# Start-up load order and queues, PSUM banks of the early hidden-state transposes, and placement of the in-place down-weight sums

A Trainium2 kernel in raw Bass for eight cores, reviewed for correctness before it was run.

## The reference

~~~python
import numpy as np
import jax
import jax.numpy as jnp
def _softmax(x, axis=-1):
    return jax.nn.softmax(x, axis=axis)
def _gelu(x):
    return jax.nn.gelu(x, approximate=True)
def _silu(x):
    return jax.nn.silu(x)
def _sigmoid(x):
    return jax.nn.sigmoid(x)
def _layernorm(x, axis=-1, eps=1e-5):
    m = jnp.mean(x, axis=axis, keepdims=True)
    v = jnp.var(x, axis=axis, keepdims=True)
    return (x - m) / jnp.sqrt(v + eps)
def _scatter_add(tgt, idx, src, axis=0):
    return tgt.at[idx].add(src)
def _segment_sum(src, seg, n):
    return jax.ops.segment_sum(src, seg, n)
kernel_name = 'mk_seq_preln_d1_jaxref_1024_ed2715'
def setup_inputs(seed: int = 0):
    np.random.seed(seed)
    _w = jnp.asarray
    def _L0_attn_setup():
        import jax, jax.numpy as jnp
        import numpy as np
        B, S, E, H = (2, 2048, 1024, 16)
        D = E // H
        key = jax.random.key(seed)
        ks = jax.random.split(key, 8)
        hidden_states = jax.random.normal(ks[0], (B, S, E), dtype=jnp.float32)
        Wq = jax.random.normal(ks[1], (E, E), dtype=jnp.float32) * 0.02
        Wk = jax.random.normal(ks[2], (E, E), dtype=jnp.float32) * 0.02
        Wv = jax.random.normal(ks[3], (E, E), dtype=jnp.float32) * 0.02
        bq = jnp.zeros((E,), jnp.float32)
        bk = jnp.zeros((E,), jnp.float32)
        bv = jnp.zeros((E,), jnp.float32)
        eye = jnp.eye(E, dtype=jnp.float32)
        Wfq = eye + jax.random.normal(ks[4], (E, E), dtype=jnp.float32) * 0.02
        Wfk = eye + jax.random.normal(ks[5], (E, E), dtype=jnp.float32) * 0.02
        bfq = jnp.zeros((E,), jnp.float32)
        bfk = jnp.zeros((E,), jnp.float32)
        return dict(hidden_states=hidden_states, Wq=Wq, bq=bq, Wk=Wk, bk=bk, Wv=Wv, bv=bv, Wfq=Wfq, bfq=bfq, Wfk=Wfk, bfk=bfk)
    _L0_attn_in = _L0_attn_setup()
    def _L0_ffn_setup():
        import jax, jax.numpy as jnp
        import numpy as np
        HIDDEN = 1024
        INNER = 4096
        def _weight_quant(w):
            scale = 1.0 / jnp.clip(jnp.mean(jnp.abs(w)), 1e-05)
            wq = jnp.clip(jnp.round(w * scale), -1.0, 1.0) / scale
            return w + jax.lax.stop_gradient(wq - w)
        def _act_quant(x):
            scale = 127.0 / jnp.clip(jnp.max(jnp.abs(x), axis=-1, keepdims=True), 1e-05)
            xq = jnp.clip(jnp.round(x * scale), -128.0, 127.0) / scale
            return x + jax.lax.stop_gradient(xq - x)
        def _bitlinear(x, w):
            return jnp.einsum('bsi,oi->bso', _act_quant(x), _weight_quant(w))
        key = jax.random.key(seed)
        k0, k1, k2, k3 = jax.random.split(key, 4)
        x = jax.random.normal(k0, (4, 2048, HIDDEN), dtype=jnp.float32)
        w_gate = jax.random.normal(k1, (INNER, HIDDEN), dtype=jnp.float32) / np.sqrt(HIDDEN)
        w_up = jax.random.normal(k2, (INNER, HIDDEN), dtype=jnp.float32) / np.sqrt(HIDDEN)
        w_down = jax.random.normal(k3, (HIDDEN, INNER), dtype=jnp.float32) / np.sqrt(INNER)
        return {'x': x, 'w_gate': w_gate, 'w_up': w_up, 'w_down': w_down}
    _L0_ffn_in = _L0_ffn_setup()
    _d = {
        "L0_attn_hidden_states": _L0_attn_in["hidden_states"],
        "L0_attn_Wq": _L0_attn_in["Wq"],
        "L0_attn_bq": _L0_attn_in["bq"],
        "L0_attn_Wk": _L0_attn_in["Wk"],
        "L0_attn_bk": _L0_attn_in["bk"],
        "L0_attn_Wv": _L0_attn_in["Wv"],
        "L0_attn_bv": _L0_attn_in["bv"],
        "L0_attn_Wfq": _L0_attn_in["Wfq"],
        "L0_attn_bfq": _L0_attn_in["bfq"],
        "L0_attn_Wfk": _L0_attn_in["Wfk"],
        "L0_attn_bfk": _L0_attn_in["bfk"],
        "L0_ffn_w_gate": _L0_ffn_in["w_gate"],
        "L0_ffn_w_up": _L0_ffn_in["w_up"],
        "L0_ffn_w_down": _L0_ffn_in["w_down"],
    }
    _x0 = _d["L0_attn_hidden_states"]
    _d["L0_attn_hidden_states"] = jax.random.normal(jax.random.fold_in(jax.random.key(seed), 1), (4, 4096, 1024), dtype=_x0.dtype)
    del _x0
    return _d
def reference(L0_attn_hidden_states, L0_attn_Wq, L0_attn_bq, L0_attn_Wk, L0_attn_bk, L0_attn_Wv, L0_attn_bv, L0_attn_Wfq, L0_attn_bfq, L0_attn_Wfk, L0_attn_bfk, L0_ffn_w_gate, L0_ffn_w_up, L0_ffn_w_down):
    def _L0_attn_ref(hidden_states, Wq, bq, Wk, bk, Wv, bv, Wfq, bfq, Wfk, bfk):
        import jax, jax.numpy as jnp
        import numpy as np
        B, S, E, H = (2, 2048, 1024, 16)
        D = E // H
        b, s, e = hidden_states.shape
        d = e // H
        q = jax.nn.softmax((hidden_states @ Wq.T + bq) @ Wfq.T + bfq, axis=-1)
        k = jax.nn.softmax((hidden_states @ Wk.T + bk) @ Wfk.T + bfk, axis=-1)
        v = hidden_states @ Wv.T + bv
        split = lambda t: t.reshape(b, s, H, d).transpose(0, 2, 1, 3)
        q, k, v = (split(q), split(k), split(v))
        scores = jnp.einsum('bhsd,bhtd->bhst', q, k)
        probs = scores / jnp.sum(scores, axis=-1, keepdims=True)
        ctx = jnp.einsum('bhst,bhtd->bhsd', probs, v)
        return ctx.transpose(0, 2, 1, 3).reshape(b, s, e)
    def _L0_ffn_ref(x, w_gate, w_up, w_down):
        import jax, jax.numpy as jnp
        import numpy as np
        HIDDEN = 1024
        INNER = 4096
        def _weight_quant(w):
            scale = 1.0 / jnp.clip(jnp.mean(jnp.abs(w)), 1e-05)
            wq = jnp.clip(jnp.round(w * scale), -1.0, 1.0) / scale
            return w + jax.lax.stop_gradient(wq - w)
        def _act_quant(x):
            scale = 127.0 / jnp.clip(jnp.max(jnp.abs(x), axis=-1, keepdims=True), 1e-05)
            xq = jnp.clip(jnp.round(x * scale), -128.0, 127.0) / scale
            return x + jax.lax.stop_gradient(xq - x)
        def _bitlinear(x, w):
            return jnp.einsum('bsi,oi->bso', _act_quant(x), _weight_quant(w))
        gate = jax.nn.silu(_bitlinear(x, w_gate))
        up = _bitlinear(x, w_up)
        return _bitlinear(gate * up, w_down)
    x = L0_attn_hidden_states
    x = x + _L0_attn_ref(_layernorm(x, axis=-1), L0_attn_Wq, L0_attn_bq, L0_attn_Wk, L0_attn_bk, L0_attn_Wv, L0_attn_bv, L0_attn_Wfq, L0_attn_bfq, L0_attn_Wfk, L0_attn_bfk)
    x = x + _L0_ffn_ref(_layernorm(x, axis=-1), L0_ffn_w_gate, L0_ffn_w_up, L0_ffn_w_down)
    return x
~~~

## The kernel before

This version passed the check below.

Parts that the change does not touch are left out, as marked.

~~~python
import numpy as np
import ml_dtypes
import concourse.bass as bass
import concourse.mybir as mybir
from concourse.bass_utils import run_bass_kernel_spmd
from contextlib import ExitStack
F32 = mybir.dt.float32
F16 = mybir.dt.float16
BF16 = mybir.dt.bfloat16
I32 = mybir.dt.int32
F8 = mybir.dt.float8e4
AX = mybir.AxisListType.X
ALU = mybir.AluOpType
ACTF = mybir.ActivationFunctionType
bfd = ml_dtypes.bfloat16
D = 1024
CH = D // 128
DI = 4096
NPAIR = 8
PSTR = 130
EPS = 1e-5
TQ = 16
TKV = 32
NQ = TQ * 128
ROUND32 = 12582912.0
ROUND16 = 1536.0
DEFER = 5
NE = 8
NWST = 4
NWF = 3
NP1 = 10
NRET = 3
NPRE = 3
LAG = 3
NXF = 6
PAIR0 = 2
NPT = 3
FIRST_D = (4, 4)
# ... lines 39 to 43 left out
class Program:
    COUNT = {"tensor": "cPE", "vector": "cDV", "scalar": "cAC",
# ... lines 46 to 51 left out
    def at(self, *name):
        if name not in self.tokens:
            self.tokens[name] = Token(name)
        return self.tokens[name]
    def put(self, eng, fn, after=(), done=None, sem=None):
        by = 16 if sem else 1
        sem = sem or (self.COUNT[eng] if done else None)
        if sem:
            self.count[sem] = self.count.get(sem, 0) + by
# ... lines 61 to 82 left out
def build_nc():
    nc = bass.Bass("TRN2", target_bir_lowering=False,
                   dynamic_dma_scratch_size=1024)
    P = Program()
    at = P.at
    def ext(name, shape, dt=F32):
        return nc.dram_tensor(name, shape, dt, kind="ExternalInput")
# ... lines 90 to 96 left out
    y_out = nc.dram_tensor("y", [NQ, D], F32, kind="ExternalOutput")
    s_eq = nc.dram_tensor("s_eq", [TQ * D, 128], BF16, kind="Internal")
    s_hq = nc.dram_tensor("s_hq", [2 * DI, 128], BF16, kind="Internal")
# ... lines 100 to 113 left out
    rJK = rSM + 2304
    identb = sb("identb", 128, BF16, rSM)
    identh = sb("identh", 128, F16, rSM + 256)
    ones = sb("ones", 128, F32, rSM + 512)
# ... lines 118 to 150 left out
    lg = sb("lg", 2 * D, F32, rLG)
    hqs = sb("hqs", DI, BF16, rLG)
    xTs = [sb(f"xT{k}", D, BF16, o) for k, o in enumerate(
        [rXT, rXT + 2048, rXT + 4096, rXT + 6144, rXT + 8192, rXT + 10240,
# ... lines 155 to 157 left out
    NEQ = len(eqs)
# ... lines 159 to 195 left out
    MORD = (3, 5, 4, 2, 1, 7, 6)
    M_L = {1: (0, 0), 2: (1, 0), 3: (0, 0), 4: (1, 1), 5: (0, 1), 6: (1, 0),
           7: (0, 1)}
    M_R = {1: wsum(0), 2: wd_q(0, 0), 3: wsum(1), 4: wsum(2), 5: wd_q(1, 1),
           6: wd_q(0, 1), 7: wd_q(1, 0)}
    M_W = {1: ("ws", 0, 7), 2: None, 3: ("ws", 1, 7), 4: ("ws", 2, 7),
           5: None, 6: ("ws", 3, 7), 7: ("ws", 4, 7)}
    M_E = {1: 3, 2: 2, 3: None, 4: None, 5: 1, 6: 5, 7: 4}
    M_C = {1: [(0, 0, 1), (1, 1, 1)], 2: [(1, 0, 1), (1, 1, -1)],
           3: [(0, 1, 1), (1, 1, 1)], 4: [(0, 0, 1), (1, 0, 1)],
           5: [(0, 0, -1), (0, 1, 1)], 6: [(1, 1, 1)], 7: [(0, 0, 1)]}
    M_LAST = {}
# ... lines 208 to 238 left out
    ps = st.enter_context(nc.psum_tensor("ps", [128, 4096], F32))
    AB = [ps[:, 0:1024], ps[:, 1024:2048]]
    G = [ps[:, 0:512], ps[:, 512:1024]]
    U = [ps[:, 1024:1536], ps[:, 1536:2048]]
    T = ps[:, 2048:2560]
    Tb, Th = T.bitcast(BF16), T.bitcast(F16)
    KB = [ps[:, 2560:3072], ps[:, 3072:3584], ps[:, 3584:4096]]
    def pe(fn, after=(), done=None):
        P.put("tensor", fn, after, done)
    def dv(fn, after=(), done=None):
        P.put("vector", fn, after, done)
    def ac(fn, after=(), done=None):
        P.put("scalar", fn, after, done)
    def gp(fn, after=(), done=None):
        P.put("gpsimd", fn, after, done)
    def sp(sem, out, in_, after=(), done=None):
        P.put("sync", lambda e: e.dma_start(out, in_), after, done, sem)
    def spt(sem, out, in_, after=(), done=None):
        P.put("sync", lambda e: e.dma_start(out, in_, transpose=True), after,
              done, sem)
    def acd(sem, out, in_, after=(), done=None):
        P.put("scalar", lambda e: e.dma_start(out, in_), after, done, sem)
    chunks = []
    wnat3 = wnat[...].rearrange("p (j d) -> p j d", d=D)
    def rows(name, j, dst):
        return (name, j, w_in[name].ap()[j * 128:(j + 1) * 128, :],
                lambda s: s, dst[:, j * D:(j + 1) * D])
    def block(b, h):
        return ("wk", 2 * b + h,
                w_in["wk"].ap()[h * 512:(h + 1) * 512,
                                b * 256:(b + 1) * 256]
                .rearrange("(j p) c -> p j c", p=128),
                lambda s: s.rearrange("p (j c) -> p j c", c=256),
                wnat3[:, 4 * h:4 * h + 4, b * 256:(b + 1) * 256])
    chunks += [rows("wvT", j, wv) for j in range(CH)]
    chunks += [rows("wfkT", j, wfT) for j in range(CH)]
    chunks += [block(b, h) for b in range(4) for h in range(2)]
    for j in range(CH):
        chunks += [rows("wq", j, wnat), rows("wfqT", j, wfT)]
    NV = 24
    chunk_id = {(c[0], c[1]): n for n, c in enumerate(chunks)}
    def cast_of(name, j):
        return at("cast", chunk_id[name, j])
    def slot_of(n):
        return stage[:, (n % 8) * D:(n % 8 + 1) * D]
    def load_chunk(n):
        name, j, src, view, _ = chunks[n]
        sp(f"dS{n % 8}", view(slot_of(n)), src,
           [at("cast", n - 8) if n >= 8 else None], ("chunk", n))
    def on_dve(n):
        return n >= 8 and (n % 2 == 0 if n < NV else n % 4 != 3)
    def cast_chunk(n, engs="va"):
        name, j, _, view, o_ = chunks[n]
        if ("v" if on_dve(n) else "a") not in engs:
            return
        i_ = view(slot_of(n))
        after = [at("chunk", n)]
        if n >= NV:
            after.append(at("BK"))
        if on_dve(n):
            dv(lambda e: e.tensor_copy(o_, i_), after, ("cast", n))
        else:
            ac(lambda e: e.activation(o_, i_, ACTF.Copy, bias=0.0, scale=1.0),
               after, ("cast", n))
    WI = [wg_in, wu_in, wd_in]
    def unit_src(w, u):
        if w < 2:
            c, h = u // 2, u % 2
            return WI[w].ap()[c * 128:(c + 1) * 128, h * 2048:(h + 1) * 2048]
        return wd_in.ap()[u * 256:(u + 1) * 256, :].rearrange(
            "(c p) i -> p c i", p=128)
    def unit_dst(w, u):
        return (wg8, wu8, wd8)[w][:, u * 2048:(u + 1) * 2048]
    kept = list(range(16 - NRET, 16))
    rest = list(range(16 - NRET))
    units = [(1, 1, u) for u in rest + kept] + [(1, 0, u) for u in rest]
    units += [(2, 1, u) for u in kept] + [(1, 0, u) for u in kept]
    own = [(2, 1, u) for u in rest] + [(2, 0, u) for u in kept + rest]
    for u in range(NP1):
        own[4 * u + 3:4 * u + 3] = [(1, 2, u)]
    units += own
    NA = len(units)
    units += [(1, 2, u) for u in range(NP1, 16)]
    units += [(2, 2, u) for u in kept + rest]
    unit_id = {k: n for n, k in enumerate(units)}
    cq_slot = {5 + m: m for m in range(9)}
    slot_len = [4 + (4 if i >= NE else 0) +
                (4 if i in cq_slot or TQ <= i < TKV - DEFER else 0)
                for i in range(TKV - 2)]
    slot_units = {i: [] for i in range(TKV)}
# ... lines 329 to 356 left out
    ready = {0: [at("CQ", 8)], 1: [at("cast", len(chunks) - 1),
                                   at("cast", len(chunks) - 2)]}
    def unit_load(n, put=None):
        ps_, w, u = units[n]
        dst = wslot(n)
# ... lines 362 to 365 left out
        if wslot_of[n] is None:
            if ps_ == 1:
                (put or sp)(f"dR{w}{u}", dst, unit_src(w, u), ready[w], ("wld", n))
            return
        (put or sp)(f"dW{wslot_of[n]}", dst, unit_src(w, u), [before[n]],
                    ("wld", n))
    def unit_gp(n):
# ... lines 373 to 431 left out
    def xsrc(i):
        t, src = (i, x_oth) if i < TQ else (i - TQ, x_own)
        return src.ap()[t * 128:(t + 1) * 128, :]
    slot_q = {i: i - TQ for i in range(TQ, TKV - DEFER)}
    late_q = list(range(TQ - DEFER, TQ))
    item_no = [0]
    bank_free = [at("VR", 0), at("VR", 1)]
    item_bank = {}
    def item(key, lhs, rhs, after, done, freed, bank=None):
        b = item_no[0] % 2 if bank is None else bank
        item_no[0] += 1
        item_bank[key] = b
# ... lines 444 to 460 left out
    def pe_xt4(i):
        for c in range(CH):
            pe(lambda e, c=c: e.transpose(
                bank4(i)[:, c * 128:(c + 1) * 128],
                xh[:, c * 128:(c + 1) * 128], identb[...]),
               [at("XH", i), at("ids")] if c == 0 else (),
               ("XT", i) if c == CH - 1 else None)
# ... lines 468 to 486 left out
    def brep_lhs(k):
        return lambda c: brep[:, k * D + c * 128:k * D + c * 128 + 128]
    t_free = [at("VR", 2)]
    def pe_xt(i):
        for c in range(CH):
            pe(lambda e, c=c: e.transpose(
                Tb[:, c * 128:(c + 1) * 128], xh[:, c * 128:(c + 1) * 128],
                identb[...]),
               [at("XH", i), at("ids"), t_free[0]] if c == 0 else (),
               ("XT", i) if c == CH - 1 else None)
        t_free[0] = at("XTe", i)
    def pe_kv(i):
        s = i % 2
        for pr in range(NPAIR):
            o = KB[pr // 3][:, PSTR * (pr % 3):PSTR * (pr % 3) + 129]
            pe(lambda e, pr=pr, o=o: e.matmul(
                o, ek[:, s * D + pr * 128:s * D + pr * 128 + 128],
# ... lines 504 to 512 left out
    def pe_v(i):
        item(("V", i), x_lhs(i), w_rhs(wv),
             [at("XTe", i)], ("V", i), at("VR" if i < NE else "VC", i))
    def pe_q(t, bank=None):
        item(("Q", t), x_lhs(TQ + t), w_rhs(wcq), [at("CQe", 7)], ("Q", t),
             at("TQ", t), bank)
    def pe_cq(m):
        if m < 8:
# ... lines 521 to 542 left out
    for i in range(TKV):
# ... lines 544 to 551 left out
        if i in mean_at:
            mean_pe(mean_at[i], t_free[0])
            t_free[0] = at("mean", mean_at[i])
        if i == TKV - 1:
            pe_q(late_q[0])
        elif i:
            pe_k(i + 1)
        if i >= NE:
            pe_kv(i)
        elif i:
            pe_kv(i - 1)
        if NE <= i + 2 < TKV:
            pe_xt(i + 2)
    pe_q(late_q[1])
    def pe_ctx(t, part, bank, free):
        prs = range(3 * part, min(3 * part + 3, NPAIR))
        for k, pr in enumerate(prs):
            pe(lambda e, k=k, pr=pr: e.matmul(
                bank[:, PSTR * k:PSTR * k + PSTR],
                eld[t % 2][:, pr * 128:pr * 128 + 128],
                kvs[:, pr * PSTR:pr * PSTR + PSTR],
                start=(k == 0), stop=(pr in (2, 5, 7))),
               [at("eld", t), at("kvs", 0), at("kvs", 2), free]
               if k == 0 else (),
               ("ctx", t, part) if pr in (2, 5, 7) else None)
    def pe_at(t):
        for c in range(CH):
            pe(lambda e, c=c: e.transpose(
                Th[:, c * 128:(c + 1) * 128], aq16[:, c * 128:(c + 1) * 128],
                identh[...]),
               [at("aq16", t), t_free[0]] if c == 0 else (),
               ("AT", t) if c == CH - 1 else None)
        t_free[0] = at("aqT", t)
    def pe_down(t, h):
        for c in range(32):
            b, o = hqT_at(t, c)
            pe(lambda e, c=c, b=b, o=o: e.matmul(
                KB[1 + h], b[:, o:o + 128],
                wd8[:, c * D + 512 * h:c * D + 512 * h + 512],
                start=(c == 0), stop=(c == 31)),
               [at("hqT", t, c // 16), at("unit", unit_id[2, 2, c // 2]),
                at("y", t - 1, h) if t else at("cm", LAG + 1, 1 + h)],
               ("down", t, h) if c == 31 else None)
    m_free = [at("y", 2 * PAIR0 - 1, 0), at("y", 2 * PAIR0 - 1, 1)]
    m_bank, m_no = {}, [0]
    def pe_m(p, m):
        k = m_no[0] % 2
        m_no[0] += 1
        m_bank[p, m] = KB[1 + k]
        a, r = M_L[m]
        l_ = hqT_half(2 * p + a, r)
        ts = (2 * p, 2 * p + 1) if m in (4, 2, 1, 7, 6) else (2 * p,)
        after = [m_free[k]] + [at("hqT", t, h) for t in ts for h in range(2)]
        after.append(at(*M_W[m]) if p == PAIR0 and M_W[m] else None)
        after.append(at("e", p, M_E[m], 1) if M_E[m] else None)
        for c in range(16):
            pe(lambda e, c=c: e.matmul(
                KB[1 + k], l_[:, c * 128:c * 128 + 128], M_R[m][:, c, :],
                start=(c == 0), stop=(c == 15)),
               after if c == 0 else (), ("M", p, m) if c == 15 else None)
        a, h, _ = M_C[m][-1]
        m_free[k] = at("yp", p, m, a, h)
    def pe_downs(t):
        for d in down_at(t):
            if d[0] == "D":
                pe_down(d[1], 0)
                pe_down(d[1], 1)
            else:
                for m in d[2]:
                    pe_m(d[1], m)
    for p in range(3):
        pe_ctx(0, p, KB[p], None)
    pe_q(late_q[2])
    pe_q(late_q[3], 0)
    pe_q(late_q[4], 1)
    pe_at(0)
    gfree = {0: [at("TQ", late_q[3])], 1: [at("TQ", late_q[3])]}
    ufree = {0: [at("TQ", late_q[4])], 1: [at("TQ", late_q[4])]}
    def hqe(t, g):
        return ("hqT", t, g // 2) if g % 2 else ("hqe", t, g)
    def pe_hqt(t, g):
        for c in range(CH):
            o = g * D + c * 128
            pe(lambda e, c=c, o=o: e.transpose(
                Tb[:, c * 128:(c + 1) * 128], hqs[:, o:o + 128], identb[...]),
               [at("hq", t, g), t_free[0]] if c == 0 else (),
               ("HT", t, g) if c == CH - 1 else None)
        t_free[0] = at(*hqe(t, g))
    def pe_half(t, oc, out, w8, after, done):
        a = aqT[:, (t % 2) * D:(t % 2 + 1) * D]
        for c in range(CH):
            pe(lambda e, c=c: e.matmul(
                out, a[:, c * 128:c * 128 + 128],
                w8[:, c * DI + 512 * oc:c * DI + 512 * oc + 512],
                start=(c == 0), stop=(c == CH - 1)),
               after if c == 0 else (), done if c == CH - 1 else None)
    WL = max(unit_id[2, w, u] for w in range(2) for u in range(16))
    def ctx_bank(t, part):
        return KB[part] if t <= LAG + 1 else (KB[0], T, KB[0])[part]
    for t in range(TQ):
        if 0 < t <= LAG:
            for k in range(3):
                pe_ctx(t + 1, k, KB[k], at("cm", t, 2) if k == 0 else None)
        for oc in range(8):
            b = oc % 2
            pe_half(t, oc, G[b], wg8,
                    gfree[b] + [at("aqT", t), at("unit", WL)], ("G", t, oc))
            pe_half(t, oc, U[b], wu8, ufree[b], ("U", t, oc))
            gfree[b], ufree[b] = [at("silu", t, oc)], [at("h", t, oc)]
            if t == 1 and oc == 1:
                mean_pe(2, t_free[0])
                t_free[0] = at("mean", 2)
            if oc == 0 and (t == 0 or LAG < t < TQ - 1):
                pe_ctx(t + 1, 0, KB[0], at("cm", t, 2))
                if t == 0:
                    pe_ctx(t + 1, 1, KB[1], None)
                    pe_ctx(t + 1, 2, KB[2], None)
                else:
                    pe_ctx(t + 1, 1, T, t_free[0])
                    t_free[0] = at("cm", t + 1, 1)
            if LAG < t < TQ - 1 and oc == 1:
                pe_ctx(t + 1, 2, KB[0], at("cm", t + 1, 0))
            if 0 < t <= NPT and 2 <= oc < 6:
                pe_hqt(t - 1, oc - 2)
            if t + 1 < TQ and oc == 6:
                pe_at(t + 1)
            if (t, oc) == FIRST_D:
                pe_down(0, 0)
                pe_down(0, 1)
        pe_downs(t)
    pe_downs(TQ)
    def load_x(i):
        s = i % 4
        sp(f"dX{s}", xr[:, s * D:(s + 1) * D], xsrc(i),
           [at("XH", i - 4) if i >= 4 else None], ("x", i))
    def load_bias(n, dst, done, after=()):
        sp("dC" + n, dst[...], b_in[n].ap().rearrange("(a d) -> a d", a=1)
           .broadcast_to([128, D]), after, done)
    sp("dC0", identb[...], id_b.ap())
    sp("dC0", identh[...], id_h.ap(), (), ("ids",))
    load_x(0)
    load_x(1)
    load_chunk(0)
    load_chunk(1)
    load_x(2)
    load_chunk(2)
    load_chunk(3)
    load_x(3)
    for n in range(4, 8):
        load_chunk(n)
    for i in range(4, NE):
        load_x(i)
    sp("dC2", b8[:, 0:CH], bk8.ap())
    sp("dC2", b8[:, CH:2 * CH], bq8.ap(), (), ("b8",))
    for n in range(8, NV):
        load_chunk(n)
    load_bias("bfk", bkc, ("bfk",))
    for n in range(4):
        unit_load(n)
    for n in range(NV, NV + 8):
        load_chunk(n)
    unit_load(4)
    def load_xf(t):
        if t < 4:
            free = at("XH", TKV - 4 + t)
        elif t < NXF:
            free = at("unit", last_x)
        else:
            free = at("yst", t - NXF)
        s = t % NXF
        sp(f"dX{s}" if s < 4 else f"dF{s}", xf(t), xsrc(TQ + t), [free],
           ("x2in", t))
    for i in range(TKV):
        if i < 2:
            for n in range(NV + 8 + 4 * i, NV + 12 + 4 * i):
                load_chunk(n)
        if i == NE:
            load_bias("bfq", bqc, ("bfq",), [at("VE", 7)])
            load_bias("bv", bvb, ("biases",), [at("VE", 5)])
        if 4 <= i < TKV - 4:
            load_x(i + 4)
        elif i >= TKV - 4:
            load_xf(i + 4 - TKV)
        for n in slot_units[i]:
            if n > 4 and wslot_of[n] is not None:
                unit_load(n)
# ... lines 738 to 742 left out
    def store_y(t):
        sp(f"dY{t % NXF}", y_out.ap()[t * 128:(t + 1) * 128, :], xf(t),
           [y_done(t, 0), y_done(t, 1)], ("yst", t))
    def hq_out(t):
# ... lines 747 to 751 left out
    def move_hq(t, h):
        r = s_hq.ap()[(t % 2) * DI + 2048 * h:(t % 2) * DI + 2048 * h + 2048, :]
        sp(f"dH{h}", r.rearrange("(c n) k -> n c k", n=128),
           hqs[:, 2048 * h:2048 * h + 2048].rearrange(
               "p (c k) -> p c k", k=128),
           [at("hq", t, 2 * h), at("hq", t, 2 * h + 1),
            at("hqT", t - 2, h) if t >= 2 else None], ("hst", t, h))
    def load_hq(t, h):
# ... lines 760 to 771 left out
    for t in range(TQ):
        if t + 2 < TQ:
            load_eld(t + 2)
        if t > NPT:
            hq_out(t - 1)
            hq_back(t - 1)
        if t > LAG:
            store_y(t - 1 - LAG)
        if NXF <= t + 2 < TQ:
            load_xf(t + 2)
    hq_out(TQ - 1)
    hq_back(TQ - 1)
    for t in range(TQ - 1 - LAG, TQ):
        store_y(t)
    P.put("sync", lambda e: e.nop(),
          [at("yst", t) for t in range(TQ - NXF, TQ)])
    def dv_stats(i):
        s = i % 4
        x = xr[:, s * D:(s + 1) * D]
# ... lines 791 to 794 left out
        dv(lambda e: e.bn_aggr(mv[:, 2 * s:2 * s + 2],
                               bnst[:, s * 12:s * 12 + 12]),
           [at("bn", i, 0), at("bn", i, 1)], ("mv", i))
    def ac_r(i):
        s = i % 4
        ac(lambda e: e.activation(
# ... lines 801 to 803 left out
        ac(lambda e: e.activation(
            rr[:, s:s + 1], lnv[:, s:s + 1], ACTF.Exp, bias=0.0,
            scale=-0.5), [at("lnv", i)], ("r", i))
    def dv_xh(i):
        s = i % 4
        dv(lambda e: e.tensor_scalar(
# ... lines 810 to 812 left out
    def dv_xte(i):
        b = bank4(i) if i < 4 else Tb
        dv(lambda e: e.tensor_copy(xT_of(i)[...], b),
           [at("XT", i)], ("XTe", i))
# ... lines 817 to 843 left out
               ("MQ", t))
    def dv_rz(i):
        s = i % 2
        dv(lambda e: e.reciprocal(rz[:, s:s + 1], zk[:, s:s + 1]),
           [at("EK", i)], ("rz", i))
    def dv_cqe(m):
        b = AB[item_bank[("CQ", m)]]
        if m < 8:
            dv(lambda e: e.tensor_copy(wcq[:, m * D:(m + 1) * D], b),
               [at("CQ", m), at("VE", m // 2)], ("CQe", m))
        else:
            dv(lambda e: e.tensor_tensor(bqc[...], bqc[...], b, op=ALU.add),
               [at("CQ", m), at("bfq")], ("CQe", m))
    def dv_brep(k):
        dv(lambda e: e.tensor_copy(
            brep[:, k * D:(k + 1) * D].rearrange("p (c m) -> p c m", m=128),
            b8[:, k * CH:(k + 1) * CH].rearrange("p (c m) -> p c m", m=1)
            .broadcast_to([128, CH, 128])), [at("b8")], ("brep", k))
    def evac(put, o, i_, after, done):
        if put == "v":
            dv(lambda e: e.tensor_copy(o, i_), after, done)
        else:
            ac(lambda e: e.activation(o, i_, ACTF.Copy, bias=0.0, scale=1.0),
               after, done)
    def v_raw(i):
        b = (ps[:, 1024 * i:1024 * i + 1024] if i < 4 else
             AB[item_bank[("V", i)]])
        evac("v" if i == 2 else "a", vraw(i), b, [at("V", i)], ("VR", i))
    def cke(m):
        evac("v" if m % 2 == 0 else "a", wck[:, m * D:(m + 1) * D],
             AB[item_bank[("CK", m)]], [at("CK", m)], ("CKe", m))
    def dv_in(i):
        dv_stats(i)
        ac_r(i)
        dv_xh(i)
    dv(lambda e: e.memset(ones[...], 1.0), (), ("ones",))
    dv(lambda e: e.memset(cst[:, 0:1], EPS))
    dv(lambda e: e.memset(cst[:, 1:2], -ROUND32))
    dv(lambda e: e.memset(kvs[...], 0.0), (), ("memset",))
    for i in range(2):
        dv_stats(i)
        ac_r(i)
    cast_chunk(0)
    cast_chunk(1)
    dv_xh(0)
    dv_xte(0)
    dv_xh(1)
    dv_stats(2)
    ac_r(2)
    cast_chunk(2)
    cast_chunk(3)
    dv_xte(1)
    dv_xh(2)
    dv_xte(2)
    dv_stats(3)
    ac_r(3)
    for n in range(4, 8):
        cast_chunk(n)
    dv_xh(3)
    dv_xte(3)
    for i in (4, 5):
        dv_stats(i)
        ac_r(i)
    dv_xh(4)
    for i in range(3):
        v_raw(i)
    dv_xte(4)
    v_raw(3)
    dv_xh(5)
    for i in range(5, NE):
        if i + 1 < NE:
            dv_stats(i + 1)
            ac_r(i + 1)
        dv_xte(i)
        if i + 1 < NE:
            dv_xh(i + 1)
        cast_chunk(2 * i - 2)
        cast_chunk(2 * i - 1)
        v_raw(i - 1)
    dv_brep(0)
    dv_brep(1)
    cast_chunk(14)
    cast_chunk(15)
    v_raw(NE - 1)
# ... lines 928 to 953 left out
    for i in range(TKV):
        dv_rz(i)
        if NE <= i + 2 < TKV:
            dv_xh(i + 2)
        if i < 4:
            for n in range(NV + 4 * i, NV + 4 * i + 4):
                if n not in (NV, NV + 1, NV + 2, NV + 4):
                    cast_chunk(n, "v")
        if NE <= i + 3 < TKV:
            dv_stats(i + 3)
        if i in mean_at:
            mean_dv1(mean_at[i])
# ... lines 966 to 975 left out
    dv_tq(late_q[0])
    def kvs_evac(put, name):
        banks = (0,) if name == 0 else (1, 2)
        for b in banks:
            npr = 3 if b < 2 else 2
            pv = KB[b][:, 0:npr * PSTR].rearrange("p (c k) -> p c k", k=PSTR)
            kv = kvs[:, 3 * b * PSTR:(3 * b + npr) * PSTR].rearrange(
                "p (c k) -> p c k", k=PSTR)
            for h in range(2):
                p0 = 64 * h
                put(kv[p0:p0 + 64, :, p0:p0 + 64],
                    pv[p0:p0 + 64, :, p0:p0 + 64], None)
                put(kv[p0:p0 + 64, :, 128 + h:129 + h],
                    pv[p0:p0 + 64, :, 128:129],
                    ("kvs", b) if h and b in (0, 2) else None)
# ... lines 991 to 993 left out
    dv_tq(late_q[1])
    def dv_ctx(t, part, bank):
        npr = 3 if part < 2 else 2
        r = rden[:, 6 * part:6 * part + 2 * npr]
        pv = bank[:, 0:npr * PSTR].rearrange("p (c k) -> p c k", k=PSTR)
        o = tmp[:, 384 * part:384 * part + npr * 128]
        x2 = xf(t, 384 * part, 384 * part + npr * 128)
# ... lines 1001 to 1003 left out
        dv(lambda e: e.tensor_tensor(
# ... lines 1005 to 1007 left out
            .broadcast_to([128, npr, 2, 64]), op=ALU.mult),
           [at("rden", t, part)], ("cm", t, part))
        dv(lambda e: e.tensor_tensor(x2, x2, o, op=ALU.add),
           [at("cm", t, part), at("xb", t)], ("x2", t, part))
    def rsqrt(y, t):
        v, q = nw[:, 0:1], nw[:, 1:2]
# ... lines 1014 to 1077 left out
    for p in range(3):
        dv_ctx(0, p, KB[p])
    dv_ln2a(0)
    dv_tq(late_q[2])
# ... lines 1082 to 1111 left out
    def dv_e(p, k):
# ... lines 1113 to 1123 left out
        for n in range(2):
            o_ = hqT_half(*o)[:, D * n:D * n + D]
            i_ = hqT_half(*i)[:, D * n:D * n + D]
            dv(lambda e, o_=o_, i_=i_: e.tensor_tensor(o_, o_, i_, op=op),
               after, ("e", p, k, n))
    def w_sum(put, k, j):
        o, x, y, op = [
            (wsum(0), wd_q(0, 0), wd_q(1, 1), ALU.add),
# ... lines 1132 to 1136 left out
        after = [at("unit", len(units) - 1)]
        if k > 2:
            after += [at("down", 2 * PAIR0 - 1, 1),
                      at("ws", (1, 2)[k - 3], 7)]
        put(lambda e: e.tensor_tensor(o[:, sl, :], x[:, sl, :], y[:, sl, :],
                                      op=op, saturate=False), after,
            ("ws", k, j))
    def dv_downs(t):
        for d in down_at(t):
            if d[0] == "D":
                l = ws_down[d[1]]
                for h in range(2):
                    for k, j in l[h * len(l) // 2:(h + 1) * len(l) // 2]:
                        w_sum(dv, k, j)
                    dv_y(d[1], h)
                continue
            p = d[1]
            for m in d[2]:
                if m == MORD[0]:
                    for k in (2 * p, 2 * p + 1):
                        dv_dsc(k)
                dv_yp(p, m)
                if m == 3:
                    dv_e(p, 2)
                    dv_e(p, 3)
                if m == 5:
                    dv_e(p, 4)
                if m == 2:
                    dv_e(p, 5)
    def dv_y(t, h):
        x2 = xf(t, 512 * h, 512 * h + 512)
        if h == 0:
            dv_dsc(t)
        dv(lambda e: e.scalar_tensor_tensor(
            x2, KB[1 + h], hsc[:, 8 * (t % 4) + 3:8 * (t % 4) + 4], x2,
            op0=ALU.mult, op1=ALU.add),
           [at("down", t, h), at("dsc", t)], ("y", t, h))
    def dv_hqe(t, g):
        b, o = hqT_at(t, 8 * g)
        dv(lambda e: e.tensor_copy(b[:, o:o + D], Tb),
           [at("HT", t, g), at("Q", TQ - 1), at("EQ", TQ - 2)] +
           [at("eqs", TQ - 1 - k) for k in range(NEQ)], hqe(t, g))
    def dv_h(t, oc):
        s, s2, k = 8 * (t % 2), 4 * (t % 2), oc // 2
        sl = silu[:, (oc % 2) * 512:(oc % 2) * 512 + 512]
        dv(lambda e: e.scalar_tensor_tensor(
            hmid[:, 512 * oc:512 * oc + 512], U[oc % 2], l2[:, s + 6:s + 7],
            sl, op0=ALU.mult, op1=ALU.mult),
           [at("U", t, oc), at("silu", t, oc), at("sgu", t, 1),
            at("hq", t - 1, k) if t else
            (at("EQ", late_q[2 * k - 2]) if k > 1 else None)],
           ("h", t, oc))
        if oc % 2:
            dv(lambda e: e.tensor_reduce(
                hmx[:, s2 + k:s2 + k + 1], hmid[:, D * k:D * k + D],
                axis=AX, op=ALU.max, apply_absolute_value=True),
               [at("h", t, oc), at("h", t, oc - 1)], ("hmx", t, k))
    def dv_hscale(t):
        s, s2 = 8 * (t % 4), 4 * (t % 2)
        dv(lambda e: e.tensor_reduce(hsc[:, s:s + 1], hmx[:, s2:s2 + 4],
                                     axis=AX, op=ALU.max),
           [at("hmx", t, 3)], ("hm", t))
        dv(lambda e: e.tensor_scalar(
            hsc[:, s + 1:s + 2], hsc[:, s:s + 1], EPS, 1.0 / 127.0,
            op0=ALU.max, op1=ALU.mult), [at("hm", t)], ("hc", t))
        dv(lambda e: e.reciprocal(hsc[:, s + 2:s + 3], hsc[:, s + 1:s + 2]),
           [at("hc", t)], ("hs", t))
    ws_dve = {(7, j): [(3, j)] for j in range(8)}
    ws_down = {1: [(1, j) for j in range(8)], 2: [(2, j) for j in range(4)],
               3: [(2, j) for j in range(4, 8)]}
    for t in range(TQ):
        if t == 1:
            mean_dv1(2)
        if 0 < t <= LAG:
            for k in range(3):
                dv_ctx(t + 1, k, ctx_bank(t + 1, k))
        for oc in range(8):
            dv_h(t, oc)
            if 0 < t <= NPT and 2 <= oc < 6:
                dv_hqe(t - 1, oc - 2)
            if t == 1 and oc == 1:
                mean_dv2(2)
            if t + 1 < TQ:
                if oc == 0 and not 0 < t <= LAG:
                    dv_ctx(t + 1, 0, ctx_bank(t + 1, 0))
                    dv_ctx(t + 1, 1, ctx_bank(t + 1, 1))
                if oc == 1 and not 0 < t <= LAG:
                    dv_ctx(t + 1, 2, ctx_bank(t + 1, 2))
                if oc == 2:
                    dv_ln2a(t + 1)
                if oc == 3:
                    dv_ln2b(t + 1)
                if oc == 4:
                    dv_ln2c(t + 1)
                if oc == 6:
                    dv_aqt(t + 1)
                if oc == 5 and t % 2 == 0 and 2 * PAIR0 + 2 <= t < TQ:
                    dv_e(t // 2 - 1, 1)
            if (t, oc) == FIRST_D:
                dv_y(0, 0)
                dv_y(0, 1)
            for k, j in ws_dve.get((t, oc), ()):
                w_sum(dv, k, j)
        dv_hscale(t)
        if t == TQ - 1:
            dv_e(TQ // 2 - 1, 1)
        dv_downs(t)
# ... lines 1244 to 1267 left out
    def ac_eq(t):
        k = t % NEQ
        ac(lambda e: e.activation(
# ... lines 1271 to 1273 left out
           ("EQ", t))
        acd(f"dE{k}", s_eq.ap()[t * D:(t + 1) * D, :].rearrange(
            "(c n) k -> n c k", n=128),
            eqs[k][...].rearrange("p (c k) -> p c k", k=128),
# ... lines 1278 to 1280 left out
    for i in range(TKV):
        us = slot_units[i]
        ac_ve(i)
        for w in (1, 0):
            if i == (14, 4)[w]:
                for u in kept:
                    unit_load(unit_id[1, w, u], acd)
        if i < 4:
            for n in range(NV + 4 * i, NV + 4 * i + 4):
# ... lines 1290 to 1293 left out
        if NE <= i + 3 < TKV:
            ac_r(i + 3)
        if i in slot_q:
            ac_eq(slot_q[i])
# ... lines 1298 to 1323 left out
    def ac_hq(t, g):
        ac(lambda e: e.activation(
            hqs[:, g * D:(g + 1) * D], hmid[:, g * D:(g + 1) * D],
            ACTF.Copy, bias=-ROUND32, scale=1.0),
           [at("hr", t, g)] + ([at("HT", t - 1, g) if t <= NPT else
                                at("hst", t - 1, g // 2)] if t else
                               [at("EQ", TQ - 4), at("EQ", TQ - 2)]),
           ("hq", t, g))
    for t in range(TQ):
        us = ffn_units.get(t, {})
        early = 0 < t <= LAG + 1
        for oc in range(8):
            if early and oc < 2:
                ac_hq(t - 1, 2 * oc)
                ac_silu(t, oc)
                ac_hq(t - 1, 2 * oc + 1)
            else:
                ac_silu(t, oc)
            if t + 1 < TQ and oc == 5:
                ac_aq(t + 1)
            if oc in us:
                unit_ac(us[oc])
                if us[oc] + NWF < len(units):
                    unit_load(us[oc] + NWF, acd)
        if t > LAG:
            for g in range(4):
                ac_hq(t, g)
    def gp_xb(t):
        gp(lambda e: e.tensor_tensor(xf(t), xf(t), bvb[...], op=ALU.add),
           [at("x2in", t), at("biases")], ("xb", t))
    def gp_hr(t, g):
        o = hmid[:, g * D:(g + 1) * D]
        k = 8 * (t % 4) + 2
        gp(lambda e: e.tensor_scalar(
            o, o, hsc[:, k:k + 1], ROUND32, op0=ALU.mult, op1=ALU.add),
           [at("hs", t)], ("hr", t, g))
    for i in range(TKV):
        for n in slot_units[i]:
            unit_gp(n)
    gp_xb(0)
    gp_xb(1)
    ws_pool = {5: [(0, j) for j in range(8)], 6: [(4, j) for j in range(8)]}
    for t in range(TQ):
        if t:
            for g in range(4):
                gp_hr(t - 1, g)
        if t + 2 < TQ and t != FIRST_D[0]:
            gp_xb(t + 2)
        for n in ffn_units.get(t, {}).values():
            unit_gp(n)
        if t == FIRST_D[0]:
            gp_xb(t + 2)
        for k, j in ws_pool.get(t, ()):
            w_sum(gp, k, j)
    for g in range(4):
        gp_hr(TQ - 1, g)
    names = sorted(P.count)
    for n in names:
        sems[n] = st.enter_context(nc.semaphore(n))
    with nc.Block() as blk:
        blk.tensor(lambda e: P.run("tensor", e, sems))
        blk.vector(lambda e: P.run("vector", e, sems))
        blk.scalar(lambda e: P.run("scalar", e, sems))
        blk.gpsimd(lambda e: P.run("gpsimd", e, sems))
        blk.sync(lambda e: P.run("sync", e, sems))
    st.close()
    return nc
def _layouts(inputs):
    def f32(n):
        return np.asarray(inputs[n], np.float32)
    hs = f32("L0_attn_hidden_states")
    B, S, _ = hs.shape
    half = S // 2
    base = {
        "wk": np.ascontiguousarray(f32("L0_attn_Wk")),
        "wfkT": np.ascontiguousarray(f32("L0_attn_Wfk").T),
        "wvT": np.ascontiguousarray(f32("L0_attn_Wv").T),
        "wq": np.ascontiguousarray(f32("L0_attn_Wq")),
        "wfqT": np.ascontiguousarray(f32("L0_attn_Wfq").T),
        "bk8": np.ascontiguousarray(f32("L0_attn_bk").reshape(CH, 128).T),
        "bq8": np.ascontiguousarray(f32("L0_attn_bq").reshape(CH, 128).T),
# ... lines 1405 to 1421 left out
def kernel(**inputs):
    nc = build_nc()
    res = run_bass_kernel_spmd(nc, _layouts(inputs), core_ids=list(range(8)))
    B, S, E = inputs["L0_attn_hidden_states"].shape
# ... lines 1426 to 1432 left out
~~~

## The change

The change shortens the start by issuing the first four weight-chunk loads from the scalar queue, so the sync queue can bring the first activation tiles at once, and by normalising tile 0 before the statistics of tile 1. In the FFN, the early transposes of the quantised hidden state leave the shared bank `T` and alternate between `KB[1]` and `KB[2]`, so that consecutive groups of a tile no longer queue behind one another or behind the other users of `T`. The fifth down-weight sum moves from GpSimd to VectorE at t=7, and the fourth moves up to t=6, which relieves GpSimd and still delivers both before the Strassen products that need them.

~~~diff
--- before.py
+++ after.py
@@ -280,11 +280,11 @@
     def cast_of(name, j):
         return at("cast", chunk_id[name, j])
     def slot_of(n):
         return stage[:, (n % 8) * D:(n % 8 + 1) * D]
-    def load_chunk(n):
+    def load_chunk(n, put=None):
         name, j, src, view, _ = chunks[n]
-        sp(f"dS{n % 8}", view(slot_of(n)), src,
+        (put or sp)(f"dS{n % 8}", view(slot_of(n)), src,
            [at("cast", n - 8) if n >= 8 else None], ("chunk", n))
     def on_dve(n):
         return n >= 8 and (n % 2 == 0 if n < NV else n % 4 != 3)
     def cast_chunk(n, engs="va"):
@@ -589,9 +589,9 @@
                 KB[1 + h], b[:, o:o + 128],
                 wd8[:, c * D + 512 * h:c * D + 512 * h + 512],
                 start=(c == 0), stop=(c == 31)),
                [at("hqT", t, c // 16), at("unit", unit_id[2, 2, c // 2]),
-                at("y", t - 1, h) if t else at("cm", LAG + 1, 1 + h)],
+                at("y", t - 1, h) if t else at(*hqe(NPT - 1, 2 + h))],
                ("down", t, h) if c == 31 else None)
     m_free = [at("y", 2 * PAIR0 - 1, 0), at("y", 2 * PAIR0 - 1, 1)]
     m_bank, m_no = {}, [0]
     def pe_m(p, m):
@@ -629,15 +629,17 @@
     ufree = {0: [at("TQ", late_q[4])], 1: [at("TQ", late_q[4])]}
     def hqe(t, g):
         return ("hqT", t, g // 2) if g % 2 else ("hqe", t, g)
     def pe_hqt(t, g):
+        bank = KB[1 + g % 2].bitcast(BF16)
         for c in range(CH):
             o = g * D + c * 128
             pe(lambda e, c=c, o=o: e.transpose(
-                Tb[:, c * 128:(c + 1) * 128], hqs[:, o:o + 128], identb[...]),
-               [at("hq", t, g), t_free[0]] if c == 0 else (),
+                bank[:, c * 128:(c + 1) * 128], hqs[:, o:o + 128],
+                identb[...]),
+               [at("hq", t, g), at(*hqe(t, g - 2)) if g > 1 else
+                at("cm", t + 2, 1 + g)] if c == 0 else (),
                ("HT", t, g) if c == CH - 1 else None)
-        t_free[0] = at(*hqe(t, g))
     def pe_half(t, oc, out, w8, after, done):
         a = aqT[:, (t % 2) * D:(t % 2 + 1) * D]
         for c in range(CH):
             pe(lambda e, c=c: e.matmul(
@@ -650,9 +652,10 @@
         return KB[part] if t <= LAG + 1 else (KB[0], T, KB[0])[part]
     for t in range(TQ):
         if 0 < t <= LAG:
             for k in range(3):
-                pe_ctx(t + 1, k, KB[k], at("cm", t, 2) if k == 0 else None)
+                pe_ctx(t + 1, k, KB[k], at("cm", t, 2) if k == 0 else
+                       at(*hqe(t - 2, 1 + k)) if t > 1 else None)
         for oc in range(8):
             b = oc % 2
             pe_half(t, oc, G[b], wg8,
                     gfree[b] + [at("aqT", t), at("unit", WL)], ("G", t, oc))
@@ -686,17 +689,13 @@
            [at("XH", i - 4) if i >= 4 else None], ("x", i))
     def load_bias(n, dst, done, after=()):
         sp("dC" + n, dst[...], b_in[n].ap().rearrange("(a d) -> a d", a=1)
            .broadcast_to([128, D]), after, done)
+    load_x(0)
     sp("dC0", identb[...], id_b.ap())
     sp("dC0", identh[...], id_h.ap(), (), ("ids",))
-    load_x(0)
     load_x(1)
-    load_chunk(0)
-    load_chunk(1)
     load_x(2)
-    load_chunk(2)
-    load_chunk(3)
     load_x(3)
     for n in range(4, 8):
         load_chunk(n)
     for i in range(4, NE):
@@ -879,14 +878,17 @@
     dv(lambda e: e.memset(ones[...], 1.0), (), ("ones",))
     dv(lambda e: e.memset(cst[:, 0:1], EPS))
     dv(lambda e: e.memset(cst[:, 1:2], -ROUND32))
     dv(lambda e: e.memset(kvs[...], 0.0), (), ("memset",))
-    for i in range(2):
-        dv_stats(i)
-        ac_r(i)
+    for n in range(4):
+        load_chunk(n, acd)
+    dv_stats(0)
+    ac_r(0)
+    dv_xh(0)
+    dv_stats(1)
+    ac_r(1)
     cast_chunk(0)
     cast_chunk(1)
-    dv_xh(0)
     dv_xte(0)
     dv_xh(1)
     dv_stats(2)
     ac_r(2)
@@ -1172,9 +1174,10 @@
             op0=ALU.mult, op1=ALU.add),
            [at("down", t, h), at("dsc", t)], ("y", t, h))
     def dv_hqe(t, g):
         b, o = hqT_at(t, 8 * g)
-        dv(lambda e: e.tensor_copy(b[:, o:o + D], Tb),
+        bank = KB[1 + g % 2].bitcast(BF16)
+        dv(lambda e: e.tensor_copy(b[:, o:o + D], bank),
            [at("HT", t, g), at("Q", TQ - 1), at("EQ", TQ - 2)] +
            [at("eqs", TQ - 1 - k) for k in range(NEQ)], hqe(t, g))
     def dv_h(t, oc):
         s, s2, k = 8 * (t % 2), 4 * (t % 2), oc // 2
@@ -1200,9 +1203,9 @@
             hsc[:, s + 1:s + 2], hsc[:, s:s + 1], EPS, 1.0 / 127.0,
             op0=ALU.max, op1=ALU.mult), [at("hm", t)], ("hc", t))
         dv(lambda e: e.reciprocal(hsc[:, s + 2:s + 3], hsc[:, s + 1:s + 2]),
            [at("hc", t)], ("hs", t))
-    ws_dve = {(7, j): [(3, j)] for j in range(8)}
+    ws_dve = {(6 + k, j): [(3 + k, j)] for k in range(2) for j in range(8)}
     ws_down = {1: [(1, j) for j in range(8)], 2: [(2, j) for j in range(4)],
                3: [(2, j) for j in range(4, 8)]}
     for t in range(TQ):
         if t == 1:
@@ -1361,9 +1364,9 @@
         for n in slot_units[i]:
             unit_gp(n)
     gp_xb(0)
     gp_xb(1)
-    ws_pool = {5: [(0, j) for j in range(8)], 6: [(4, j) for j in range(8)]}
+    ws_pool = {5: [(0, j) for j in range(8)]}
     for t in range(TQ):
         if t:
             for g in range(4):
                 gp_hr(t - 1, g)
~~~

## The check

The check is the build for the chip, then a run in the instruction-level simulator with its race detector on. The run must end, and the outputs must be finite and agree with the reference within bounds. The ways it can end:

A. it passes
B. a data race: two accesses to the same memory (SBUF, PSUM or DRAM) that nothing orders, a PSUM bank conflict among them
C. a semaphore race: a wait that different increments can meet, or an increment or clear that is not ordered with a wait and can change what the wait sees
D. deadlock or hang: instructions wait on each other for ever, whether the build finds the cycle, the simulator stops, or the run times out
E. NaN or inf turns up in an output or on the way
F. wrong values: finite, but they differ from the reference by more than the check allows
G. a read of memory that was never written or still holds another tile's data, or an access out of bounds
H. the build refuses the kernel: no space, an operand or instruction that the hardware rules do not allow, or a check of the builder such as low-precision accumulation
I. the chip stops the program with an error

## The review, before the run

**Chunk semaphores (highest risk).** `load_chunk` signals `dS{n % 8}`, and the eight `dS` semaphores are shared by 40 chunks (8 + 8 + 8 + 16). A token's threshold comes from the running total in `put`: `self.count[sem] = self.count.get(sem, 0) + by`, with `by` 16 for a DMA. The rest of `put` is not shown. However, `blk.tensor` is emitted first and already waits on tokens of every other engine, so thresholds should be fixed at `put` time. They therefore follow the order of the Python calls.

Before the change, chunks 0 to 39 were put in ascending order. Now the sync section puts 4–7, then 8–23, 24–31 and 32–39. Only afterwards, beside the memsets, does `for n in range(4): load_chunk(n, acd)` run.

For `dS0`:
- chunk 8 gets 16, chunk 16 gets 32, chunk 24 gets 48 and chunk 32 gets 64;
- chunk 0 comes last and gets 80.

`dS1` to `dS3` follow the same pattern.

At run time chunk 0 is the first load on `dS0` and brings it to 16. `cast_chunk(0)` runs on ScalarE, because `on_dve` needs n >= 8, and it waits on `at("chunk", 0)`, that is `dS0` >= 80. The other 64 must come from chunks 8, 16, 24 and 32. Chunk 8's load waits on `at("cast", n - 8)`, which is cast 0. This is a cycle:
- ScalarE stands at cast 0.
- Sync stands at chunk 8.
- PE lacks `wv`, so `V` products cannot finish.
- VectorE stops at `v_raw(2)`.

The reverse error also exists: chunk 8's threshold of 16 is already met by chunk 0's load, so cast 8 could read the wrong data. Cast 8 lies on VectorE after `v_raw(2)`, which needs casts 0–7, so it is never reached. The hang comes first. The earlier uses of `acd` in `unit_load` do not show the fault: `dR{w}{u}` names one unit each, and the visible `dW` scalar loads are later units put after the sync ones.

**`KB[1]`/`KB[2]` for transposes.** Safe.
- `pe_hqt(t, 0/1)` waits `cm(t+2, 1/2)`, the last read of that bank's ctx.
- g = 2, 3 wait `hqe(t, g-2)`, the same bank.
- The next `pe_ctx` with k = 1, 2 waits `hqe(t-2, 1+k)`, which is g = 2 or 3 on exactly that bank.
- At t = 1 no transposes precede, and the wait on `cm(1, 2)` covers the bank.
- `pe_down(0, h)` waits `hqe(2, 2+h)`, the last user of `KB[1+h]`.
- 1024 bf16 columns fill one 2 KiB bank. Each ctx group restarts with `start=(k == 0)`, so old written-bits do not matter.

**Bank `T`.** Without `pe_hqt`, the `t_free` chain still links `pe_at`, `mean_pe(2)` and the later ctx part 1.

**Weight sums.** `w_sum(3)` at t=6 waits `down(3,1)` and `ws(1,7)`; `w_sum(4)` at t=7 waits `down(3,1)` and `ws(2,7)`. This would lock up if `down(3)` ran only in `pe_downs(6)`, or if M7 of pair 2 ran there. `down_at` is not shown. The 8/4/4 split in `ws_down` suggests `down(2)` and `down(3)` share t=5, and M7 comes next to last in `MORD`, so t=7 is likely. This is a second, smaller doubt.

**Start order on VectorE.** `dv_xh(0)` before `dv_stats(1)` needs only `r(0)`, which ScalarE issues after the four DMA starts. Safe.

**Numerics.** The copies are the same, and the fp8 sums of ternary weights do not depend on the engine. Unchanged.

Least trust: `load_chunk(n, acd)` placed after the sync section has already counted the same `dS` semaphores.

A 8%, B 2%, C 4%, D 82%, E 1%, F 1%, G 1%, H 1%, I 0%.

Forecast: D.

## The result

The version deadlocked.

~~~text
DeadlockException: Deadlock detected!
simulate(): machine quiescent with 64 timeline(s) still parked — deadlock:
  core 0 I-133: parked on DeviceAcquire { device: Engine { engine: PE, component: WAIT_STAGE }, role: OTHER, parts: DeviceParts { mask: 65535, mode: 0 } }
  core 0 I-133: parked on SemWait { wait: SyncWait { sync_type: semaphore, id: 100, ant_name: Some("cAC"), wait_mode: sem_ge_imm, wait_value: Some(5), wait_reg: None }, receive_overhead_ns: 29 }
  core 0 I-134: parked on DeviceAcquire { device: Engine { engine: PE, component: WAIT_STAGE }, role: OTHER, parts: DeviceParts { mask: 65535, mode: 0 } }
  core 0 I-135: parked on DeviceAcquire { device: Engine { engine: PE, component: WAIT_STAGE }, role: OTHER, parts: DeviceParts { mask: 65535, mode: 0 } }
  core 0 I-136: parked on DeviceAcquire { device: Engine { engine: PE, component: WAIT_STAGE }, role: OTHER, parts: DeviceParts { mask: 65535, mode: 0 } }
  core 0 I-137: parked on DeviceAcquire { device: Engine { engine: PE, component: WAIT_STAGE }, role: OTHER, parts: DeviceParts { mask: 65535, mode: 0 } }
  core 0 I-138: parked on DeviceAcquire { device: Engine { engine: PE, component: WAIT_STAGE }, role: OTHER, parts: DeviceParts { mask: 65535, mode: 0 } }
  core 0 I-139: parked on DeviceAcquire { device: Engine { engine: PE, component: WAIT_STAGE }, role: OTHER, parts: DeviceParts { mask: 65535, mode: 0 } }
  core 0 I-140: parked on DeviceAcquire { device: Engine { engine: PE, component: WAIT_STAGE }, role: OTHER, parts: DeviceParts { mask: 65535, mode: 0 } }
  core 0 I-150: parked on DeviceAcquire { device: Engine 
~~~

## The repair

A later version passed the same check. Against the failing version:

~~~diff
--- before.py
+++ after.py
@@ -684,18 +684,20 @@
         pe_downs(t)
     pe_downs(TQ)
     def load_x(i):
         s = i % 4
         sp(f"dX{s}", xr[:, s * D:(s + 1) * D], xsrc(i),
            [at("XH", i - 4) if i >= 4 else None], ("x", i))
     def load_bias(n, dst, done, after=()):
         sp("dC" + n, dst[...], b_in[n].ap().rearrange("(a d) -> a d", a=1)
            .broadcast_to([128, D]), after, done)
+    for n in range(4):
+        load_chunk(n, acd)
     load_x(0)
     sp("dC0", identb[...], id_b.ap())
     sp("dC0", identh[...], id_h.ap(), (), ("ids",))
     load_x(1)
     load_x(2)
     load_x(3)
     for n in range(4, 8):
         load_chunk(n)
     for i in range(4, NE):
@@ -873,20 +875,18 @@
              AB[item_bank[("CK", m)]], [at("CK", m)], ("CKe", m))
     def dv_in(i):
         dv_stats(i)
         ac_r(i)
         dv_xh(i)
     dv(lambda e: e.memset(ones[...], 1.0), (), ("ones",))
     dv(lambda e: e.memset(cst[:, 0:1], EPS))
     dv(lambda e: e.memset(cst[:, 1:2], -ROUND32))
     dv(lambda e: e.memset(kvs[...], 0.0), (), ("memset",))
-    for n in range(4):
-        load_chunk(n, acd)
     dv_stats(0)
     ac_r(0)
     dv_xh(0)
     dv_stats(1)
     ac_r(1)
     cast_chunk(0)
     cast_chunk(1)
     dv_xte(0)
     dv_xh(1)
~~~

## Which parts matter

Each of these was run through the same check:

- only the part of the repair at lines 693 to 693 (from `load_x(0)`) of the failing version: was refused by the build ("AssertionError: ('chunk', 0) /   line 885, in build_nc: load_chunk(n, acd) /   line 286, in load_chunk: (put or sp)(f"dS{n % 8}", view(slot_of(n)), src,")
- only the part of the repair at lines 882 to 883 (from `for n in range(4):`) of the failing version: was refused by the build ("AssertionError: ('chunk', 0) /   line 1424, in kernel: nc = build_nc() /   line 1387, in build_nc: blk.scalar(lambda e: P.run("scalar", e, sems))")

## Why

**The fault.** `load_chunk` signals `dS{n % 8}`, so the 40 chunks share eight semaphores, five chunks to each. `put` keeps a running total per semaphore, `self.count[sem] = self.count.get(sem, 0) + by`, with `by` 16 for a DMA. A chunk's wait value therefore follows the order of the Python calls, over all engines. How the total is stored in the token is left out, but the repair below bears this reading out.

The change moved the calls for chunks 0 to 3 to the place after the memsets. By then the sync section had already put chunks 4 to 39. On `dS0` the calls come in the order 8, 16, 24, 32, 0, with wait values 16, 32, 48, 64 and 80. Chunks 1 to 3 likewise get 80 on `dS1` to `dS3`.

**The order on the engines.** The visible ScalarE stream begins with the four DMA starts, `ac_r(0)`, `ac_r(1)`, `cast_chunk(0)`, `cast_chunk(1)` and `ac_r(2)`. Cast 0 is on ScalarE, because `on_dve` needs `n >= 8`. It waits for `dS0` to reach 80, and chunk 0 alone brings it to 16. The other 64 must come from chunks 8, 16, 24 and 32 on the sync queue.

Sync cannot supply them:
- The load of chunk 8 waits on `at("cast", n - 8)`, which is cast 0 itself. That alone closes the cycle.
- Sync most likely stops sooner. Before chunk 8 it must issue `load_x(6)`, which waits on `XH` of tile 2. `dv_xh(2)` needs the value of `ac_r(2)`, which stands behind cast 0 on ScalarE. The wait list of `dv_xh` is left out.

**The message.** PE instruction I-133 waits for `cAC` to reach 5. The counted ScalarE increments are two from `ac_r(0)` (`lnv`, `r`), two from `ac_r(1)`, and then cast 0, which is the fifth. So PE waits for cast 0, and I-134 to I-140, parked on PE's wait stage, are only queued behind it. The ScalarE wait on `dS0` is not in the printed part of the message. Which product I-133 belongs to is not shown either.

The same misnumbering has a second face. Chunk 8's value of 16 is already met by chunk 0's load, so cast 8 could have passed before its own data arrived. The run stopped before that.

**The repair.** The loop `load_chunk(n, acd)` moves to just before `load_x(0)`, ahead of chunks 4 to 39. No visible ScalarE instruction is put between the two places, and sync's own order is unchanged. So, as far as the code shows, both engines issue the same instructions in the same order, and only the wait values differ. On `dS0` chunks 0, 8, 16, 24 and 32 now get 16, 32, 48, 64 and 80, which is the order in which they arrive. This is a cure: each wait again stands for its own chunk.

The repair is one move, and the runs of its parts show only that both halves are needed. With the loop added above but not removed below, the token `('chunk', 0)` is put twice and the build refuses it. With the loop removed and not added, the token is never put, and the build refuses that too. Neither part reached the simulator.

**Lines with no part in it.** The transposes in `KB[1]` and `KB[2]`, the new waits in `pe_ctx` and `pe_down`, the moved weight sums, the earlier `dv_xh(0)` and the place of the identity loads all stand unchanged in the version that passed. Issuing the four loads from the scalar queue also stands.

## On a chip

The kernel would hang on a chip as well, since the wait values are part of the built program and the missing increments sit behind the very wait that needs them. This rests on the code and on the Trainium skill's page "Debugging Trainium Hangs", which names an unsatisfiable set of semaphore waits as a cause of kernel hangs; no run on a chip is shown.

## The review in hindsight

The forecast D was right, and the deciding step was right. The review counted the wait values in the order of the Python calls ("chunk 0 comes last and gets 80") and then found that chunk 8's load waits on cast 0.

Two details of the picture are most likely off (the wait list of `dv_xh` is left out). "Sync stands at chunk 8" skips `for i in range(4, NE): load_x(i)`, which comes before chunk 8 on sync. `load_x(6)` there needs `XH` of tile 2. "VectorE stops at `v_raw(2)`" skips `dv_xh(2)`, which comes earlier on VectorE. Its input from `ac_r(2)` stands behind cast 0 on ScalarE. Reading the start-up calls once per engine would have shown both. Neither changes the verdict, because the wait of chunk 8 on cast 0 closes a cycle anyway.

The smaller doubt about the weight sums at t=6 and t=7 is settled: those lines are unchanged in the version that passed.

## What to carry to other kernels

Where a builder derives wait values from a running count at call time, moving a call in the source past other calls on the same semaphore changes its own value and theirs, whichever queue issues them. After such a move, list for each shared semaphore the order of the calls and the order of arrival at run time, and compare them. A value above what can arrive before its waiter hangs the kernel, and a value below its own transfer's can let a reader pass early. Place each waiter and each increment in its own engine's order to see where every engine really stops.
